# A change to a kernel

A Trainium2 kernel in Tile for eight cores. Each change is traced through the code before it is run; then its result is given, and at the end why.

## The inputs

From the reference program:

~~~python
kernel_name = 'mk_seq_preln_d1_jaxref_r4_43890f'
_drawn_inputs = setup_float32
def setup_float32(seed: int=0):
    np.random.seed(seed)
    _w = jnp.asarray
    def _L0_attn_setup():
        import jax, jax.numpy as jnp
        import numpy as np
        HEADS = 32
        key = jax.random.key(0)
        ks = jax.random.split(key, 5)
        H = 1024
        B, S = (2, 512)
        w_scale = 1.0 / np.sqrt(H)
        return {'x': jax.random.normal(ks[0], (B, S, H), dtype=jnp.float32), 'attn_qkvw': jax.random.normal(ks[1], (H, 3 * H), dtype=jnp.float32) * w_scale, 'attn_qkvb': jax.random.normal(ks[2], (3 * H,), dtype=jnp.float32) * 0.02, 'attn_ow': jax.random.normal(ks[3], (H, H), dtype=jnp.float32) * w_scale, 'attn_ob': jax.random.normal(ks[4], (H,), dtype=jnp.float32) * 0.02}
    _L0_attn_in = _L0_attn_setup()
    def _L0_ffn_setup():
        import jax, jax.numpy as jnp
        import numpy as np
        D = 1024
        F = 2752
        B, S = (4, 512)
        key = jax.random.key(0)
        k_x, k_g, k_u, k_d = jax.random.split(key, 4)
        scale = 0.02
        return {'x': jax.random.normal(k_x, (B, S, D), dtype=jnp.float32), 'W_gate': jax.random.normal(k_g, (F, D), dtype=jnp.float32) * scale, 'W_up': jax.random.normal(k_u, (F, D), dtype=jnp.float32) * scale, 'W_down': jax.random.normal(k_d, (D, F), dtype=jnp.float32) * scale}
    _L0_ffn_in = _L0_ffn_setup()
    _d = {'L0_attn_x': _L0_attn_in['x'], 'L0_attn_attn_qkvw': _L0_attn_in['attn_qkvw'], 'L0_attn_attn_qkvb': _L0_attn_in['attn_qkvb'], 'L0_attn_attn_ow': _L0_attn_in['attn_ow'], 'L0_attn_attn_ob': _L0_attn_in['attn_ob'], 'L0_ffn_W_gate': _L0_ffn_in['W_gate'], 'L0_ffn_W_up': _L0_ffn_in['W_up'], 'L0_ffn_W_down': _L0_ffn_in['W_down']}
    _x0 = _d['L0_attn_x']
    _d['L0_attn_x'] = jax.random.normal(jax.random.fold_in(jax.random.key(0), 1), (2, 1024, 1024), dtype=_x0.dtype)
    del _x0
    return _d
def setup_float32(seed=0):
    import zlib
    import numpy as np
    out = dict(_drawn_inputs(seed))
    spreads = {}
    factors = {'L0_attn_attn_qkvb': 2.756, 'L0_attn_attn_ob': 2.815}
    for name, (base, spread) in spreads.items():
        noise = np.random.default_rng([zlib.crc32(name.encode()), seed]).standard_normal(out[name].shape)
        drawn = base * np.exp(spread * noise) if base else spread * noise
        out[name] = jnp.asarray(drawn.astype(out[name].dtype))
    for name, factor in factors.items():
        out[name] = (out[name] * factor).astype(out[name].dtype)
    return out
def setup_inputs():
    return {k: jnp.asarray(v).astype(jnp.bfloat16) for k, v in setup_float32(0).items()}
~~~

## The kernel

This version passes the check below.

~~~python
import math
import concourse.bass as bass
import concourse.tile as tile
from concourse import mybir
from concourse.libnrt import PhysicalAddress, get_dma_mask_from_physical, logical_to_physical_core_id
from concourse.masks import make_identity
BF = mybir.dt.bfloat16
F32 = mybir.dt.float32
ALU = mybir.AluOpType
ACTF = mybir.ActivationFunctionType
ET = mybir.EngineType
GROUPS = [list(range(8))]
EPS = 1e-5
HD = 32
SCALE = 1.0 / math.sqrt(HD)
FS = 384
BANK = 2048
def input_shard_spec():
    return {
        "L0_attn_x": ("core_a", None, None),
        "L0_ffn_W_down": (("core_a", "core_b", "hbm"), None),
    }
def f_chunks():
    return [(c // 3, 128 * (c % 3), 128) for c in range(21)] + [(7, 320, 64)]
def mask_to(src_logical, dst_logical):
    return get_dma_mask_from_physical(
        logical_to_physical_core_id(src_logical), logical_to_physical_core_id(dst_logical)
    )
def address(logical):
    return PhysicalAddress.from_phys(logical_to_physical_core_id(logical))
def kernel(tc: tile.TileContext, ins: dict, outs: list) -> None:
    nc = tc.nc
    x = ins["L0_attn_x"]
    qkvw = ins["L0_attn_attn_qkvw"]
    qkvb = ins["L0_attn_attn_qkvb"]
    ow = ins["L0_attn_attn_ow"]
    ob = ins["L0_attn_attn_ob"]
    wg_in = ins["L0_ffn_W_gate"]
    wu_in = ins["L0_ffn_W_up"]
    wd_in = ins["L0_ffn_W_down"]
    out = outs[0]
    fcs = f_chunks()
    with tc.sbuf_pool(name="big", bufs=1) as pool, tc.psum_pool(name="ps", bufs=1) as ps, tc.manual_schedule():
        def T(name, shape, dt, off):
            return pool.tile(shape, dt, name=name, offset=off)
        def PS(name, shape, dt, bank):
            return ps.tile(shape, dt, name=name, offset=bank * BANK)
        U0 = 49152
        XT0, XH0 = U0, U0 + 16384
        junk = T("junk", [128, 1024], BF, U0 + 32768)
        un = T("un", [128, 3, 1024], BF, U0 + 34816)
        gn = T("gn", [128, 3, 1024], BF, U0 + 40960)
        ST0 = U0 + 47104
        B0 = 2 * 49152
        xT = T("xT", [128, 8, 8, 128], BF, B0)
        wqkv = T("wqkv", [128, 3, 8, 256], BF, B0 + 16384)
        gT = T("gT", [128, 3, 8, 128], BF, B0 + 28672)
        uT = T("uT", [128, 3, 8, 128], BF, B0 + 34816)
        obb = T("obb", [128, 1024], BF, B0 + 40960)
        Wo = T("Wo", [128, 8, 1024], BF, B0 + 45056)
        o = B0 + 61440
        ident = T("ident", [128, 128], BF, o); o += 256
        base = T("base", [128, 1], F32, o); o += 32
        qkb = T("qkb", [128, 4], BF, o); o += 32
        bvT = T("bvT", [128, 4, 2], BF, o); o += 32
        RC0 = o; o += 128
        ST2 = o; o += 192
        A0 = o
        QT = T("QT", [128, 2, 1024], BF, A0)
        KT = T("KT", [128, 2, 1024], BF, A0 + 4096)
        VA = T("VA", [128, 8, 8, 33], BF, A0 + 8192)
        ctx = {
            "a": T("ctxa", [128, 2, 4, 128], BF, A0 + 12416),
            "b": T("ctxb", [128, 1, 4, 128], BF, A0 + 14464),
            "c": T("ctxc", [128, 1, 4, 128], BF, A0 + 15488),
        }
        blocks = {"a": (0, 1), "b": (0,), "c": (1,)}
        P0 = A0 + 16512
        NP = 3
        Y0 = P0 + 2048 * NP
        y1 = [T(f"y1{q}", [128, 1024], F32, Y0 + 4096 * q) for q in range(2)]
        X2 = T("X2", [128, 8, 256], BF, Y0 + 8192)
        xo = [None, None]
        def load_xo(qh):
            xo[qh] = T(f"xo{qh}", [128, 1024], BF, B0 + 8192 if qh else Y0 + 4096)
            nc.sync.dma_start(out=xo[qh][:], in_=x[0, bass.ds(hsel * 128 + qh * 512, 128), :])
        xt = [T(f"x{t}", [128, 1024], BF, XT0 + 2048 * t) for t in range(8)]
        xsrc = x[0, :, :].rearrange("(t p) d -> t p d", p=128)
        for t in range(4):
            nc.sync.dma_start(out=xt[t][:], in_=xsrc[t])
        pid = nc.sync.partition_id()
        hsel = pid % 4
        def load_w(j):
            nc.sync.dma_start(
                out=wqkv[:, j, :, :],
                in_=qkvw[:, bass.ds(hsel * 256 + 1024 * j, 256)].rearrange("(k p) c -> p k c", p=128),
            )
        nc.vector.memset(base[:], -0.5)
        make_identity(nc, ident[:])
        nc.vector.memset(VA[:, :, :, 32:33], 1.0)
        load_w(1)
        for t in (4, 5):
            nc.sync.dma_start(out=xt[t][:], in_=xsrc[t])
        load_w(0)
        for j in range(2):
            nc.sync.dma_start(
                out=qkb[:, 2 * j : 2 * j + 2],
                in_=qkvb[bass.ds(hsel * 256 + 1024 * j, 256)].rearrange("(c p) -> p c", p=128),
            )
        for t in (6, 7):
            nc.sync.dma_start(out=xt[t][:], in_=xsrc[t])
        load_w(2)
        row0 = nc.s_assert_within(
            pid * FS - (pid // 7) * 320, 0, 2752 - FS, skip_runtime_bounds_check_because="pid <= 7 gives 2368 at most"
        )
        for (wt, src) in ((gn, wg_in), (un, wu_in)):
            nc.sync.dma_start(out=wt[:], in_=src[bass.ds(row0, FS), :].rearrange("(c p) d -> p c d", p=128))
        nc.sync.dma_start(out=Wo[:], in_=ow[:, :].rearrange("(k p) d -> p k d", p=128))
        nc.sync.dma_start(out=obb[:], in_=ob[:].partition_broadcast(128))
        load_xo(0)
        nc.sync.dma_start(out=bvT[:], in_=qkvb[2048:3072].rearrange("(g c p) -> p g c", p=128, c=2))
        mvs = [T(f"mv{t}", [128, 4], F32, ST0 + 96 * t + 64) for t in range(8)]
        def pow_(mv):
            nc.gpsimd.tensor_tensor(mv[:, 3:4], mv[:, 1:2], base[:], op=ALU.pow)
        def stats_dve(t):
            st = T(f"st{t}", [128, 2, 6], F32, ST0 + 96 * t)
            for hh in range(2):
                nc.vector.bn_stats(st[:, hh, :], xt[t][:, hh * 512 : (hh + 1) * 512])
            nc.vector.bn_aggr(mvs[t][:, 0:2], st[:])
            nc.vector.tensor_scalar_add(mvs[t][:, 1:2], mvs[t][:, 1:2], EPS)
            nc.vector.tensor_scalar_mul(mvs[t][:, 2:3], mvs[t][:, 0:1], -1.0)
        xh = [None] * 8
        def norm(t, eng):
            xh[t] = T(f"xh{t}", [128, 1024], BF, XH0 + 2048 * t)
            eng.tensor_scalar(xh[t][:], xt[t][:], mvs[t][:, 2:3], mvs[t][:, 3:4], op0=ALU.add, op1=ALU.mult)
        def tr_x(t, bank, on_act):
            pt = PS("ptx", [128, 8, 128], BF, bank)
            for k in range(8):
                nc.tensor.transpose(pt[:, k, :], xh[t][:, k * 128 : (k + 1) * 128], ident[:])
            (nc.scalar.copy if on_act else nc.vector.tensor_copy)(xT[:, t, :, :], pt[:])
        turn, free_banks = [0], [(2, 5, 7)]
        def qk_mm(pq, j, c, t0, t1):
            for k in range(8):
                nc.tensor.matmul(
                    pq,
                    lhsT=wqkv[:, j, k, c * 128 : (c + 1) * 128],
                    rhs=xT[:, t0 // 128 : t1 // 128, k, :],
                    start=(k == 0),
                    stop=(k == 7),
                )
        def qk_evac(pq, j, c, t0, t1, on_act=False):
            bias = qkb[:, (0 if j else 2) + c : (1 if j else 3) + c]
            if j == 1:
                dst = KT[:, c, t0:t1]
            else:
                dst = QT[:, c, t0:t1].rearrange("p (m a) -> p m a", m=4)
                pq = pq.rearrange("p (a m) -> p m a", m=4)
            if on_act:
                nc.scalar.activation(dst, pq, ACTF.Identity, bias=bias)
            else:
                nc.vector.tensor_scalar_add(dst, pq, bias)
        def fill_bank():
            turn[0] += 1
            return free_banks[0][turn[0] % len(free_banks[0])]
        def qk_half(j, c, u, bank=None):
            pq = PS("pq", [128, 512], F32, fill_bank() if bank is None else bank)
            qk_mm(pq[:, 0:256], j, c, u * 256, u * 256 + 256)
            if j == 1:
                qk_evac(pq[:, 0:256], j, c, u * 256, u * 256 + 256)
            else:
                n, v = divmod(u, 2)
                dst = QT[:, c, n * 512 : (n + 1) * 512].rearrange("p (m a) -> p m a", m=4)[:, :, 64 * v : 64 * v + 64]
                nc.vector.tensor_scalar_add(
                    dst, pq[:, 0:256].rearrange("p (a m) -> p m a", m=4), qkb[:, 2 + c : 3 + c]
                )
        def v_unit(c, t0, bank=None):
            pq = PS("pq", [128, 4, 128], F32, fill_bank() if bank is None else bank)
            for i in range(2):
                for k in range(8):
                    nc.tensor.matmul(
                        pq[:, i, :],
                        lhsT=xT[:, t0 + i, k, :],
                        rhs=wqkv[:, 2, k, c * 128 : (c + 1) * 128],
                        start=(k == 0),
                        stop=(k == 7),
                    )
            nc.vector.tensor_copy(
                VA[:, t0 : t0 + 2, 4 * c : 4 * c + 4, 0:32], pq[:, 0:2, :].rearrange("p t (h d) -> p t h d", d=32)
            )
        def tr_unit(nat, dst, c):
            pt = PS("ptx", [128, 8, 128], BF, fill_bank())
            for k in range(8):
                nc.tensor.transpose(pt[:, k, :], nat[:, c, k * 128 : (k + 1) * 128], ident[:])
            nc.vector.tensor_copy(dst[:, c, :, :], pt[:])
        def keep_warm(n):
            pq = PS("pq", [128, 512], F32, fill_bank())
            nc.tensor.matmul(pq[:, 0:n], lhsT=ident[:], rhs=KT[:, 0, 0:n], start=True, stop=True)
        groups = [
            [(0, 0), (1, 0)],
            [(2, 0), (3, 0), (4, 0)],
            [(5, 0), (6, 0), (7, 0)],
            [(0, 1), (1, 1), (2, 1)],
            [(3, 1), (4, 1)],
            [(5, 1), (6, 1), (7, 1)],
        ]
        accs = {}
        pend = []
        def scores(i):
            g, kb = divmod(i, 8)
            n = len(groups[g])
            s = PS("s", [128, n, 512], F32, 3 * (i % 2))
            for j, (h, qh) in enumerate(groups[g]):
                c, r = divmod(h, 4)
                nc.tensor.matmul(
                    s[:, j, :],
                    lhsT=KT[32 * r : 32 * r + 32, c, kb * 128 : (kb + 1) * 128],
                    rhs=QT[32 * r : 32 * r + 32, c, qh * 512 : (qh + 1) * 512],
                    start=True,
                    stop=True,
                )
            p = T("p", [128, n, 512], BF, P0 + (2048 * (i % 3) if i < 8 else 3072 * (i % 2)))
            nc.scalar.activation(p[:], s[:], ACTF.Exp, scale=SCALE)
            pend.append((g, kb, p))
        def pv():
            g, kb, p = pend.pop(0)
            items = groups[g]
            n = len(items)
            if kb == 0:
                accs[g] = PS("acc", [128, 4, 3, 33], F32, 6)
            acc = accs[g]
            first = True
            for j, (h, qh) in enumerate(items):
                for qb in range(4):
                    nc.tensor.matmul(
                        acc[:, qb, j, :],
                        lhsT=p[:, j, qb * 128 : (qb + 1) * 128],
                        rhs=VA[:, kb, h, :],
                        start=(kb == 0 and first),
                        stop=(kb == 7),
                        skip_group_check=True,
                    )
                    first = False
            if kb == 7:
                rc = T("rc", [128, 4, 3, 1], F32, RC0 + 64 * (g % 2))
                nc.vector.reciprocal(rc[:, :, 0:n], acc[:, :, 0:n, 32:33])
                j = 0
                while j < n:
                    c, r = divmod(items[j][0], 4)
                    qh = items[j][1]
                    e = j + 1
                    while e < n and items[e][0] // 4 == c:
                        e += 1
                    w = e - j
                    dst = ctx["a"][:, c] if qh == 0 else ctx["bc"[c]][:, 0]
                    nc.vector.tensor_tensor(
                        dst[:, :, 32 * r : 32 * (r + w)].rearrange("p m (h d) -> p m h d", d=32),
                        acc[:, :, j:e, 0:32],
                        rc[:, :, j:e].broadcast_to([128, 4, w, 32]),
                        op=ALU.mult,
                    )
                    j = e
        crs = {}
        def exchange(key, off):
            src = ctx[key]
            nq = src.shape[1]
            cr = crs[key] = T(f"cr{key}", [128, nq, 4, 128], BF, B0 + off)
            with tc.collective(replica_groups=GROUPS, shared_outs=[cr[:]], sems=1, stream=f"ctx{off}") as cc:
                for arm in tc.SwitchCoreId([ET.Pool], n=128):
                    rank = arm.logical % 8
                    first = arm.logical - rank % 4
                    g = rank % 4
                    for j in range(4):
                        pa = address(first + j)
                        cc.remote_dma(
                            cr[32 * g : 32 * g + 32, :, :, :].rearrange("p q m f -> p (q m f)"),
                            src[32 * j : 32 * j + 32, :, :, :].rearrange("p q m f -> p (q m f)"),
                            remote_sem=cc.sems[0],
                            pid=pa.pnc,
                            routing_id=pa.rid,
                            dma_engine_mask=mask_to(arm.logical, first + j),
                        )
                    total = sum(mask_to(first + j, arm.logical).bit_count() for j in range(4))
                    cc.wait_inc(cc.sems[0], total, acquire=[cr[:]])
        CTs = {}
        xh2 = [None, None]
        mv2 = [None, None]
        st2 = [None, None]
        def add_ob(qh):
            nc.vector.tensor_tensor(xo[qh][:], xo[qh][:], obb[:], op=ALU.add)
        def ct_unit(key, off):
            cr = crs[key]
            cs = blocks[key]
            CTs[key] = T(f"CT{key}", [128, 4, len(cs), 128], BF, B0 + off)
            pt = PS("ptx", [128, 2, 4, 128], BF, fill_bank())
            for i in range(len(cs)):
                for m in range(4):
                    nc.tensor.transpose(pt[:, i, m, :], cr[:, i, m, :], ident[:])
            for i, c in enumerate(cs):
                nc.vector.tensor_tensor(
                    CTs[key][:, :, i, :].rearrange("p g (a m) -> p m g a", m=4),
                    pt[:, i, :, :].rearrange("p m (g a) -> p m g a", g=4),
                    bvT[:, :, c : c + 1].unsqueeze(1).broadcast_to([128, 4, 4, 32]),
                    op=ALU.add,
                )
        o_bank = [None]
        def o_unit(key, n, part=None):
            qh = 0 if key == "a" else 1
            cs = blocks[key]
            if part != 1:
                o_bank[0] = PS("pq", [128, 512], F32, fill_bank())
            pq = o_bank[0]
            cols = slice(n * 512, (n + 1) * 512)
            for i, c in enumerate(cs):
                if part is not None and part != i:
                    continue
                for g in range(4):
                    nc.tensor.matmul(
                        pq[:],
                        lhsT=CTs[key][:, g, i, :],
                        rhs=Wo[:, 2 * g + c, cols],
                        start=(i == 0 and g == 0),
                        stop=(i == len(cs) - 1 and g == 3),
                    )
            if part == 0:
                return
            nc.vector.tensor_tensor(
                y1[qh][:, cols], pq[:], (y1[qh] if key == "c" else xo[qh])[:, cols], op=ALU.add
            )
            if key != "b":
                if n == 0:
                    st2[qh] = T(f"st2{qh}", [128, 2, 6], F32, ST2 + 96 * qh)
                nc.vector.bn_stats(st2[qh][:, n, :], y1[qh][:, cols])
        def ln2(qh):
            mv = mv2[qh] = T(f"mv2{qh}", [128, 4], F32, ST2 + 96 * qh + 64)
            nc.vector.bn_aggr(mv[:, 0:2], st2[qh][:])
            nc.vector.tensor_scalar_add(mv[:, 1:2], mv[:, 1:2], EPS)
            pow_(mv)
        def ln2_norm(qh):
            mv = mv2[qh]
            xh2[qh] = T(f"xh2{qh}", [128, 1024], BF, B0 + 12288 + 2048 * qh)
            for hh in range(2):
                cols = slice(hh * 512, (hh + 1) * 512)
                nc.vector.tensor_scalar(
                    xh2[qh][:, cols], y1[qh][:, cols], mv[:, 0:1], mv[:, 3:4], op0=ALU.subtract, op1=ALU.mult
                )
        def x2_unit(qh):
            pt = PS("ptx", [128, 8, 128], BF, fill_bank())
            for k in range(8):
                nc.tensor.transpose(pt[:, k, :], xh2[qh][:, k * 128 : (k + 1) * 128], ident[:])
            for kh in range(2):
                (nc.vector.tensor_copy if qh == 0 or kh else nc.scalar.copy)(
                    X2[:, kh * 4 : kh * 4 + 4, qh * 128 : (qh + 1) * 128], pt[:, kh * 4 : kh * 4 + 4, :]
                )
        def gather(dst, src):
            with tc.collective(replica_groups=GROUPS, shared_outs=[dst], sems=1) as cc:
                inc = cc.remote_dma_broadcast_einops(dst, src, remote_sem=cc.sems[0], repeat="R p f -> S p R f")
                cc.wait_inc(cc.sems[0], inc, acquire=[dst])
        Ws = [[None] * 3, [None] * 3]
        def gather_gu(i, c):
            W = Ws[i][c] = T(f"W{i}{c}", [128, 8, 8, 128], BF, (0, U0)[i] + 16384 * c)
            gather(W[:].rearrange("p r k f -> p r (k f)"), (gT, uT)[i][:, c, :, :].rearrange("p k f -> p (k f)"))
        def stats_act_sum(t):
            nc.scalar.activation(junk[:], xt[t][:], ACTF.Copy, accum_out=mvs[t][:, 0:1])
            nc.gpsimd.tensor_scalar_mul(mvs[t][:, 2:3], mvs[t][:, 0:1], -1.0 / 1024)
        def stats_act_var(t):
            nc.scalar.activation(junk[:], xt[t][:], ACTF.Square, bias=mvs[t][:, 2:3], accum_out=mvs[t][:, 0:1])
            nc.gpsimd.tensor_scalar(mvs[t][:, 1:2], mvs[t][:, 0:1], 1.0 / 1024, EPS, op0=ALU.mult, op1=ALU.add)
        def warm_up(n):
            pw = PS("warm", [128, 128], F32, 0)
            for _ in range(n):
                nc.tensor.matmul(pw[:], lhsT=ident[:], rhs=ident[:], start=True, stop=True)
        warm_up(54)
        stats_dve(0)
        stats_act_sum(1)
        pow_(mvs[0])
        stats_act_var(1)
        stats_dve(2)
        pow_(mvs[1])
        norm(0, nc.vector)
        stats_act_sum(3)
        pow_(mvs[2])
        norm(1, nc.vector)
        norm(2, nc.vector)
        stats_act_var(3)
        pow_(mvs[3])
        tr_x(0, 1, False)
        tr_x(1, 2, True)
        warm_up(6)
        tr_x(2, 3, True)
        norm(3, nc.vector)
        stats_dve(4)
        pow_(mvs[4])
        norm(4, nc.gpsimd)
        warm_up(6)
        tr_x(3, 4, True)
        q0 = PS("pq", [128, 512], F32, 6)
        k0 = [PS("pq", [128, 256], F32, b) for b in (7, 5)]
        qk_mm(q0[:, 0:256], 0, 0, 0, 256)
        qk_mm(k0[0][:], 1, 0, 0, 256)
        qk_mm(q0[:, 256:512], 0, 0, 256, 512)
        qk_evac(k0[0][:], 1, 0, 0, 256, on_act=True)
        qk_evac(q0[:], 0, 0, 0, 512, on_act=True)
        qk_mm(k0[1][:], 1, 0, 256, 512)
        qk_evac(k0[1][:], 1, 0, 256, 512, on_act=True)
        stats_dve(5)
        pow_(mvs[5])
        norm(5, nc.gpsimd)
        stats_dve(6)
        pow_(mvs[6])
        def trw(i):
            nat, dst = ((gn, gT), (un, uT))[i // 3]
            tr_unit(nat, dst, i % 3)
        def load_dn():
            nonlocal dn
            dn = T("dn", [128, 2752], BF, B0 + 16384)
            nc.sync.dma_start(out=dn[:], in_=wd_in[:, :])
        def qk(j, c, u, bank=None):
            return lambda: qk_half(j, c, u, bank)
        def v(c, t0, bank=None):
            return lambda: v_unit(c, t0, bank)
        def o_(key, n, part=None):
            return lambda: o_unit(key, n, part)
        before = {
            0: [v(0, 0), lambda: stats_dve(7), lambda: pow_(mvs[7]), lambda: norm(6, nc.vector)],
            1: [v(0, 2), lambda: norm(7, nc.vector)],
            2: [lambda: tr_x(4, 2, True), lambda: tr_x(5, 5, False)],
            3: [lambda: tr_x(6, 7, False)],
            4: [v(0, 4, 7)],
            5: [qk(0, 1, 0, 2)],
            6: [qk(0, 1, 1, 7)],
            7: [v(0, 6, 2)],
            8: [v(1, 0)],
            9: [qk(1, 1, 1)],
            10: [v(1, 2)],
            11: [qk(1, 1, 2)],
            12: [v(1, 4)],
            13: [qk(1, 1, 3)],
            14: [v(1, 6)],
            15: [lambda: trw(3), lambda: gather_gu(1, 0)],
            17: [qk(0, 0, 2)],
            18: [lambda: add_ob(0)],
            19: [qk(0, 0, 3)],
            21: [lambda: trw(1)],
            23: [lambda: trw(4)],
            25: [qk(0, 1, 2)],
            27: [qk(0, 1, 3)],
            29: [lambda: ct_unit("a", 4096)],
            30: [o_("a", 0, 0)],
            31: [o_("a", 0, 1)],
            33: [o_("a", 1, 0), lambda: add_ob(1)],
            34: [o_("a", 1, 1), lambda: ln2(0), lambda: ln2_norm(0)],
            36: [lambda: trw(2)],
            38: [lambda: x2_unit(0)],
            42: [lambda: trw(5)],
            44: [lambda: ct_unit("b", 6144)],
            45: [o_("b", 0)],
            46: [o_("b", 1)],
        }
        for i in range(24, 48):
            before.setdefault(i, [lambda: keep_warm(512)])
        after = {
            3: [qk(1, 0, 2, 5), lambda: tr_x(7, 2, True)],
            4: [qk(1, 0, 3, 5)],
            6: [qk(1, 1, 0, 5)],
            13: [lambda: trw(0), lambda: gather_gu(0, 0)],
            24: [lambda: exchange("a", 43008), lambda: gather_gu(0, 1), lambda: gather_gu(1, 1)],
            28: [lambda: load_xo(1), load_dn],
            40: [lambda: exchange("b", 2048), lambda: gather_gu(0, 2)],
        }
        dn = None
        for i in range(48):
            if i == 8:
                free_banks[0] = (7,)
            scores(i)
            for f in before.get(i, ()):
                f()
            if i == 8:
                pv()
            if i > 1:
                pv()
            for f in after.get(i, ()):
                f()
        pv()
        free_banks[0] = (6, 7)
        exchange("c", 3072)
        gather_gu(1, 2)
        hT = T("hT", [128, 22, 256], BF, A0)
        SG0 = A0 + 12416
        cnt = [0]
        def gu(ci, t0, t1):
            r, f0, w = fcs[ci]
            n = t1 - t0
            pg = PS("pg", [128, 2, 256], F32, cnt[0] % 4)
            for gi in range(2):
                for k in range(8):
                    nc.tensor.matmul(
                        pg[0:w, gi, 0:n],
                        lhsT=Ws[gi][f0 // 128][:, r, k, f0 % 128 : f0 % 128 + w],
                        rhs=X2[:, k, t0:t1],
                        start=(k == 0),
                        stop=(k == 7),
                    )
            sg = T("sg", [128, 256], BF, SG0 + 512 * (cnt[0] % 2))
            cnt[0] += 1
            nc.scalar.activation(sg[0:w, 0:n], pg[0:w, 0, 0:n], ACTF.Silu)
            nc.vector.tensor_tensor(hT[0:w, ci, t0:t1], sg[0:w, 0:n], pg[0:w, 1, 0:n], op=ALU.mult)
        E = 12
        order = sorted(range(22), key=lambda ci: (fcs[ci][1] // 128, ci))
        for ci in order[:5]:
            gu(ci, 0, 128)
        ct_unit("c", 7168)
        gu(order[5], 0, 128)
        o_unit("c", 0)
        o_unit("c", 1)
        ln2(1)
        ln2_norm(1)
        gu(order[6], 0, 128)
        dT = T("dT", [128, 22, 128], BF, P0)
        nc.vector.memset(dT[64:128, 21, :], 0.0)
        for c0 in range(0, 22, 4):
            pt = PS("ptd", [128, 4, 128], BF, 4 + c0 // 4 % 4)
            cs = fcs[c0 : c0 + 4]
            for i in range(len(cs)):
                f0, w = (c0 + i) * 128, cs[i][2]
                nc.tensor.transpose(pt[0:w, i, :], dn[:, f0 : f0 + w], ident[:])
            if c0 < 20:
                nc.scalar.copy(dT[:, c0 : c0 + 4, :], pt[:])
            else:
                nc.scalar.copy(dT[:, 20, :], pt[:, 0, :])
                nc.scalar.copy(dT[0:64, 21, :], pt[0:64, 1, :])
        for ci in order[7:E]:
            gu(ci, 0, 128)
        x2_unit(1)
        Wd = T("Wd", [128, 8, 22, 128], BF, B0)
        gather(Wd[:].rearrange("p r k f -> p r (k f)"), dT[:].rearrange("p k f -> p (k f)"))
        for ci in order[E:]:
            gu(ci, 0, 256)
        for ci in order[:E]:
            gu(ci, 128, 256)
        pieces = [(0, 0, 512), (0, 512, 512), (1, 0, 512), (1, 512, 256), (1, 768, 256)]
        gaths, off = [], 0
        for i, (tb, c0, w) in enumerate(pieces):
            gaths.append(T(f"gath{i}", [128, 8, w], BF, off))
            off += 16 * w
        with tc.collective(replica_groups=GROUPS, shared_outs=[g[:] for g in gaths], sems=len(pieces)) as cc:
            foff = P0
            for i, (tb, c0, w) in enumerate(pieces):
                fin = T(f"fin{i}", [128, w], BF, foff)
                foff += 2 * w
                po = PS("po", [128, 512], F32, 4 + i % 4)
                for ci, (r, f0, fw) in enumerate(fcs):
                    nc.tensor.matmul(
                        po[:, 0:w],
                        lhsT=hT[0:fw, ci, tb * 128 : (tb + 1) * 128],
                        rhs=Wd[0:fw, c0 // 128 : (c0 + w) // 128, ci, :],
                        start=(ci == 0),
                        stop=(ci == 21),
                    )
                nc.vector.tensor_tensor(fin[:], po[:, 0:w], y1[tb][:, c0 : c0 + w], op=ALU.add)
                for arm in tc.SwitchCoreId([ET.Pool, ET.SP, ET.Activation], n=128):
                    rank = arm.logical % 8
                    root = arm.logical - rank
                    pa = address(root)
                    cc.remote_dma(
                        gaths[i][:, rank, :],
                        fin[:],
                        remote_sem=cc.sems[i],
                        pid=pa.pnc,
                        routing_id=pa.rid,
                        dma_engine_mask=mask_to(arm.logical, root),
                    )
                    if rank == 0:
                        total = sum(mask_to(root + r, root).bit_count() for r in range(8))
                        cc.wait_inc(cc.sems[i], total, acquire=[gaths[i][:]])
                        for b in range(2):
                            (nc.sync, nc.scalar)[b].dma_start(
                                out=out[b, tb * 512 : (tb + 1) * 512, c0 : c0 + w].rearrange("(g j) d -> j g d", g=4),
                                in_=gaths[i][:, 4 * b : 4 * b + 4, :],
                            )
~~~

## The check

Each version is built for the chip and then run in the instruction-level simulator with its race detector on. The run must end, and the outputs must be finite and agree with the reference within bounds. A version can fail by a data race, a semaphore race, a deadlock, NaN or inf, wrong values, a read of memory that it has not written, or a refusal by the build. The simulator fills memory that was never written with NaN and refuses most reads of bytes that still belong to an earlier tile. Tile gives a tile its slot at its first write; tiles of one tag take their slots in the order in which the code first writes them, while other ready work may be reordered; a deadlock over slots is found when the kernel is built. The race detector takes semaphore waits and drains, with what follows from them, as order. Queue order serves between TensorE's matmuls and transposes, except in the row-tile case below; on another engine it does not order a compute instruction's write after an earlier compute instruction's read, whatever the distance. It also counts as data races, when nothing orders them, two engines on one PSUM bank and 32-partition quadrant, reads included; two matmuls from different row tiles of one tiling mode into one bank and quadrant; and two Pool instructions in which different Q7 cores both read or both write the same 16 partitions, the cores being counted from each operand's start partition. A wait on an engine's compute instruction covers its earlier compute instructions. Most reads of SBUF or PSUM bytes last written under another tensor's name are refused, padding included.

## Change 1, to the kernel above

~~~diff
--- before.py
+++ after.py
@@ -447,10 +447,10 @@
             29: [lambda: ct_unit("a", 4096)],
             30: [o_("a", 0, 0)],
             31: [o_("a", 0, 1)],
-            33: [o_("a", 1, 0), lambda: add_ob(1)],
-            34: [o_("a", 1, 1), lambda: ln2(0), lambda: ln2_norm(0)],
-            36: [lambda: trw(2)],
-            38: [lambda: x2_unit(0)],
+            34: [o_("a", 1, 0), lambda: add_ob(1)],
+            35: [o_("a", 1, 1), lambda: ln2(0), lambda: ln2_norm(0), lambda: gather_gu(1, 1)],
+            38: [lambda: trw(2)],
+            40: [lambda: x2_unit(0)],
             42: [lambda: trw(5)],
             44: [lambda: ct_unit("b", 6144)],
             45: [o_("b", 0)],
@@ -463,7 +463,7 @@
             4: [qk(1, 0, 3, 5)],
             6: [qk(1, 1, 0, 5)],
             13: [lambda: trw(0), lambda: gather_gu(0, 0)],
-            24: [lambda: exchange("a", 43008), lambda: gather_gu(0, 1), lambda: gather_gu(1, 1)],
+            24: [lambda: exchange("a", 43008), lambda: gather_gu(0, 1)],
             28: [lambda: load_xo(1), load_dn],
             40: [lambda: exchange("b", 2048), lambda: gather_gu(0, 2)],
         }
~~~

### Trace

1. The diff by hunk.
- Hunk 1, `before`: `o_("a", 1, 0)` and `add_ob(1)` move from 33 to 34. `o_("a", 1, 1)`, `ln2(0)` and `ln2_norm(0)` move from 34 to 35, and `gather_gu(1, 1)` is appended there. `trw(2)` moves from 36 to 38 and `x2_unit(0)` from 38 to 40. Touched: PSUM bank 7, `o_bank`, `y1[0]`, `xo[1]`, `st2`, `mv2`, `xh20`, `gT`, `X2`, `W11`.
- The fill `before.setdefault(i, [lambda: keep_warm(512)])` now covers 33 and 36, and no longer covers 35 and 40.
- Hunk 2, `after[24]`: `gather_gu(1, 1)` leaves. It reads `uT[:, 1]` and writes `W11` at `U0 + 16384`.

2. Bank 7. From `i == 8` on, `free_banks[0] = (7,)`, so every `fill_bank()` returns 7. Can a `keep_warm` fall inside an open group of `o_unit`? The users in sequence:
- 29 `ct_unit`, 30 part 0, 31 part 1 (stop and evacuation), 32 and 33 `keep_warm`.
- 34 part 0 (`start` at `i == 0 and g == 0`), 35 part 1 (`stop` at `i == 1, g == 3`).
- 36 and 37 `keep_warm`, 38 `trw(2)`, 39 `keep_warm`, 40 `x2_unit(0)`, 41 `keep_warm`, 42 `trw(5)`.

Keys 34 and 35 are both present, so `setdefault` puts nothing between the halves. Between them run `pv()` into bank 6 and `scores(35)` at `3 * (35 % 2)`, banks 3 to 5. The Trainium skill, PSUM — Partial Sum Buffer, warns that a second first-matmul in the same bank and quadrant clears the first group's bits without any error. No such matmul reaches bank 7 here.

3. The data chain of half 0. `y1[0][:, 0:512]` is written at 31 and `[:, 512:1024]` at 35, each followed by `bn_stats`. `st2[0]` is created under `if n == 0` at 31, and `ln2(0)` follows the second `bn_stats` in the same list. `xh20` is written at 35 and read at 40. `X2[:, :, 0:128]` is first read by `gu` after the loop. Every writer precedes its reader.

4. Does `xo[0]` survive? It sits at `Y0 + 4096`, the bytes of `y1[1]`. Its last read is now at 35, and `y1[1]` is first written by `o_("b", 0)` at 45, ten trips later. `xo[1]` at `B0 + 8192` is loaded in `after[28]`, gets `obb` once at 34, and is read at 45 and 46.

5. `xh20` occupies `B0 + 12288` to `B0 + 14336`, old `xT` bytes last read at 27 by `qk(0, 1, 3)`. `crb` (`B0 + 2048`), `CTa` (`B0 + 4096` to `6144`), `CTb` (`B0 + 6144`) and `dn` (`B0 + 16384`) lie outside it. `CTa` is last read at 35 and nothing overlays it inside the loop.

6. `trw(2)` writes `gT[:, 2]` at 38 and `gather_gu(0, 2)` reads it in `after[40]`, so the order holds. It reads `gn[:, 2]`. `gn` spans `U0 + 40960` to `U0 + 47104`, which `W12` (`U0 + 32768` to `U0 + 49152`) covers only after the loop. `W02` at 32768 to 49152 ends where `U0` begins.

7. The moved gather. Its source `uT[:, 1]` is written by `trw(4)` at 23 and never rewritten. Its destination is `U0 + 16384` to `U0 + 32768`, exactly the eight `xh` tiles (`XH0 + 2048 * t`), last read by `tr_x(7, 2, True)` in `after[3]`. `junk` starts at `U0 + 32768`, outside that range. The first read of `Ws[1][1]` is `gu(order[7])`: `order` begins with the seven chunks of `f0 == 0`. That is after the loop and behind `cc.wait_inc(cc.sems[0], inc, acquire=[dst])`.

8. The sequence of collectives. Before: W00, W10, ctx a, W01, W11, ctx b, W02, ctx c, W12, Wd, and last the one over `gaths`. After: the same list, since `before[35]` lies between `after[24]` and `after[40]`. All eight cores trace the same code, so the peers meet in one order. How `tc.collective` assigns and reuses semaphores is not printed.

9. Can the later issue close a cycle? GpSimd now has `pow_(mv)` of `ln2(0)` ahead of the gather instead of behind it. `pow_` depends on `bn_aggr`, then `o_unit("a")`, `ct_unit("a")` and `exchange("a")`, all issued earlier, and none needs `W11`. `ln2_norm(0)` waits on `pow_` alone. `exchange("b")` at 40 needs `ctxb`, written at `kb == 7` of group 4, which depends on no gather. Each wait points backwards in program order on every core.

10. GpSimd neighbours. `pow_` uses `mv[:, 3:4]`, `mv[:, 1:2]` and `base[:]`, all starting at partition 0 over 128 partitions, so each core keeps its own 16. The gather shares no bytes with it. On VectorE, `add_ob(1)` and the moved evacuations keep their tile dependencies, for which Tile emits the waits.

11. Weighing. No shape, offset or operand changes, and the arithmetic is the same. The riskiest new access is the split group in bank 7 beside the shifted `keep_warm` fills, closed by keys 34 and 35 being adjacent under `before.setdefault`. Next comes the remote write into `W11`, closed by `acquire=[dst]` and the unchanged collective order. The version is expected to pass.

Verdict before the run: it passes the check (chance of passing: 91 in 100).

### Result

The version passed the check.

## Why change 1 passed

A near version deadlocked:

~~~text
concourse.bass_interp.DeadlockException: Deadlock detected!
Tile pq_2008 (needed by I-2009, InstMatmult from kernel.py::197) is waiting for a slot of tag 'offset=14336 bytes=2048 bufs=1 align_bytes=32' of pool 'ps' (bufs=1); all of that tag's slots are held by pq_1988.
If the tiles on a line above must be live at the same time, raise bufs= for their tag or give some of them another tag.
If tiles on the same bytes must be live at the same time, give one of them other bytes, for example with offset= or a larger ring window.
Core 0, ins I-2010, InstMatmult from kernel.py::234 deadlocked waiting for instruction I-2009, InstMatmult from kernel.py::197 to start in instruction I-2010
[cut]
~~~

From that version to this one:

~~~diff
--- before.py
+++ after.py
@@ -448,5 +448,5 @@
             30: [o_("a", 0, 0)],
             31: [o_("a", 0, 1)],
-            33: [o_("a", 1, 0), lambda: add_ob(1)],
+            34: [o_("a", 1, 0), lambda: add_ob(1)],
             35: [o_("a", 1, 1), lambda: ln2(0), lambda: ln2_norm(0), lambda: gather_gu(1, 1)],
             38: [lambda: trw(2)],
~~~

The weak place is the PSUM tile `pq` that `o_unit` keeps across two trips. From `i == 8` on, `free_banks[0] = (7,)`, so every `fill_bank()` gives bank 7, offset 7 × 2048 = 14336. Part 0 creates `o_bank[0]` and returns under `if part == 0`. Part 1 finishes the group and evacuates it, and only then is the slot free. The rule comes from the message and from `tc.manual_schedule()`: tiles on those bytes share one slot (`bufs=1`), and TensorE issues its instructions in the order written, so no other bank 7 tile may be first written between the halves.

The near version had part 0 at 33 and part 1 at 35. Key 34 was absent, so `before.setdefault(i, [lambda: keep_warm(512)])` put a `keep_warm` there. Its matmul is I-2009 (line 197 of the printed kernel is the matmul in `keep_warm`). It needed the slot for `pq_2008`, held by `pq_1988`, the part 0 tile, which is the only bank 7 tile still open at trip 34. I-2010, the `pv()` matmul that follows in trip 34 (line 234), waited for I-2009 to start. Part 1 comes later on TensorE, so the release could never come.

The line `34: [o_("a", 1, 0), lambda: add_ob(1)]` fills key 34 and makes the halves adjacent. The `keep_warm` fills at 33 and 36 fall outside the tile's life. The original kernel was protected the same way by keys 33 and 34. The simulator pass settles nothing about the chip: not run.

The trace in hindsight. The forecast was right. Step 2 decided it: keys 34 and 35 are both present, so `setdefault` puts nothing between the halves. It feared cleared written-bits, whereas the near version shows the breach as a deadlock over the bank 7 slot. Step 2 has one false count: `scores(35)` belongs to group 4, which has two items, so it takes banks 3 and 4, not 3 to 5; bank 7 is untouched either way. Step 8 left the semaphore handling of `tc.collective` open as unprinted, and step 9 rested on program order without those lines. The pass settles, for the simulator, that the later `gather_gu(1, 1)` raises no semaphore race or cycle.

To carry over. When moving entries of a schedule table whose gaps are filled by default, list every trip between the first write and the last read of a single-slot PSUM tile, and check that no filler or other unit asks for the same bank there.
